# A change to a kernel

A Trainium2 kernel in raw Bass. Each change is traced through the code before it is run; then its result is given, and at the end why.

## The inputs

From the reference program:

~~~python
kernel_name = 'mk_gnn_resnorm_d2_gnn_r8_c708e9'
~~~

The reference program's inputs, by name, type and shape:

~~~text
x: float32 [12500, 128]
src: int32 [200000]
dst: int32 [200000]
edge_attr3_1x32: float32 [200000, 1, 32]
edge_type_5: int32 [200000]
edge_weight1: float32 [200000, 1]
L0_gnn_w1: float32 [640, 128]
L0_gnn_b1: float32 [640]
L0_gnn_g1: float32 [128]
L0_gnn_be1: float32 [128]
L0_gnn_w2: float32 [640, 128]
L0_gnn_b2: float32 [640]
L0_gnn_g2: float32 [128]
L0_gnn_be2: float32 [128]
L1_gnn_W_in: float32 [128, 128]
L1_gnn_Wf1: float32 [32, 128]
L1_gnn_bf1: float32 [128]
L1_gnn_Wf2: float32 [128, 128]
L1_gnn_bf2: float32 [128]
L1_gnn_Wo1: float32 [128, 128]
L1_gnn_bo1: float32 [128]
L1_gnn_Wo2: float32 [128, 128]
L1_gnn_bo2: float32 [128]
~~~

## The kernel

This version passes the check below. Parts that the changes do not touch are left out, as marked.

~~~python
import numpy as np
import concourse.bass as bass
from concourse import mybir
from contextlib import ExitStack
N, E, D, T, RBF = 12500, 200000, 128, 5, 32
EPS = 1e-5
P = 128
TD = T * D
WINDOW = 128
GROUP_TILES = 4
GROUP_EDGES = GROUP_TILES * P
HALF_TILES = 2 * GROUP_TILES
ITER_TILES = 2 * HALF_TILES
COLS_HALF = HALF_TILES * P
ITERS = -(-E // (ITER_TILES * P))
HALVES = 2 * ITERS + 2
TILES = ITERS * ITER_TILES
GATHER_SLOTS = 4
PAIRS = ITERS // 2
COLS = TILES + GATHER_SLOTS * HALF_TILES
GROUPS = TILES // GROUP_TILES
RANGE_PARTS = GROUPS // GROUP_TILES
BLOCKS = -(-N // P)
NPAD = BLOCKS * P
WIDE = 512
WIDE_STEPS = -(-N // WIDE)
CHUNKS = -(-NPAD // WIDE)
# ... lines 28 to 31 left out
SLOTS = 6
OUT_SLOTS = 8
TRANS_ITERS = BLOCKS // SLOTS
LOOP4Y = (CHUNKS - 1) // 4
HIGH = BLOCKS
HOT = GROUP_TILES * HIGH
ROW = D + 16
STEP_SLOTS = 8
HOT_SLOTS = 4
FIRST_ITERS = 56
GROUPS_IN = [FIRST_ITERS * GROUP_TILES, GROUPS - FIRST_ITERS * GROUP_TILES]
STEPS_IN = [g + BLOCKS - 1 for g in GROUPS_IN]
# ... lines 44 to 49 stand in the diff
STEP_COLS = STEPS + 7
FAR = 1.0e6
EXP_LN_SET = 6
assert ITERS % 2 == 0 and FIRST_ITERS % 2 == 0 and CHUNK_ITERS % 2 == 0
assert X_COLS * X_PARTS == N and X_COLS % BN_CHUNK == 0 and GROUPS % 4 == 0
assert FIRST_STEPS >= STEPS_IN[0] and FIRST_STEPS <= WIDE and HOT <= WIDE and 4 * LOOP4Y == CHUNKS - 1
def gnn_program(nc, dram, out):
    f32, bf16, i32, i16 = mybir.dt.float32, mybir.dt.bfloat16, mybir.dt.int32, mybir.dt.int16
    ALU, ACT, AX = mybir.AluOpType, mybir.ActivationFunctionType, mybir.AxisListType
    ds = bass.ds
    ctx = ExitStack()
    with ctx:
        def sb(name, shape, dt=f32):
            return ctx.enter_context(nc.sbuf_tensor(name, shape, dt))
        def pb(name, shape):
            return ctx.enter_context(nc.psum_tensor(name, shape, f32))
        def sem(name):
            return ctx.enter_context(nc.semaphore(name))
        table = [nc.dram_tensor(f"messages_{i}", (NPAD, TD), f32).ap() for i in range(2)]
        htable = nc.dram_tensor("h_in", (NBUF, D), f32).ap()
        x1_rows = nc.dram_tensor("x1_rows", (CHUNKS * P, WIDE), f32).ap()
        sorted_rows = nc.dram_tensor("sorted_rows", (TILES * P, ROW), f32).ap()
        dst_rows = nc.dram_tensor("dst_rows", (RANGE_PARTS + 1, 4 * GROUP_EDGES), i16).ap()
        base_dram = nc.dram_tensor("group_base", (RANGE_PARTS, 4), i32).ap()
        span_dram = nc.dram_tensor("group_span", (RANGE_PARTS, 4), i32).ap()
        buf_x = sb("buf_x", [P, NBUF])
        buf_a = sb("buf_a", [P, NBUF])
        src_idx = sb("src_idx", [P, COLS], i32)
        msg_idx = sb("msg_idx", [P, COLS], i32)
        dst_local = sb("dst_local", [P, COLS])
        cutoff = sb("cutoff", [P, COLS])
        base_row = sb("base_row", [1, GROUPS + 4], i32)
        base_bc = sb("base_bc", [P, GROUPS], i32)
        span_bc = sb("span_bc", [P, GROUPS], i32)
        flag_f = sb("flag_f", [P, 1])
        flag_i = sb("flag_i", [P, 1], i32)
        idx_stage = sb("idx_stage", [P, GATHER_SLOTS, HALF_TILES], i32)
        edge_rows = sb("edge_rows", [P, 2 * HALF_TILES * ROW])
        onehot = sb("onehot", [P, 2, HALF_TILES, WINDOW])
        work = sb("work", [P, 10 * WIDE])
        x_onehot = sb("x_onehot", [P, GROUP_TILES, WIDE])
        x_rem = sb("x_rem", [P, GROUP_TILES])
# ... lines 92 to 97 stand in the diff
        b_types = [sb(f"b_types_{i}", [P, TD]) for i in range(2)]
        gamma = [sb(f"gamma_{i}", [P, 1]) for i in range(2)]
        beta = [sb(f"beta_{i}", [P, 1]) for i in range(2)]
        w_in = sb("w_in", [P, D])
        ident = sb("ident", [P, P])
        wf1 = sb("wf1", [RBF + 1, D])
        wf2 = sb("wf2", [P, D])
# ... lines 105 to 117 left out
        block_end_i = sb("block_end_i", [P, 1], i32)
# ... lines 119 to 128 left out
        ln_cols = msg_idx[:, 0:CHUNKS * 4 * 11].bitcast(f32)
# ... lines 130 to 132 left out
        half_cols = HALF_TILES * D
        gathered = [[c.rearrange("p (t n) -> p t n", t=HALF_TILES) for c in (
            edge_rows[:, 0:half_cols], edge_rows[:, half_cols:2 * half_cols],
            spare[:, at:at + half_cols], spare[:, at + half_cols:at + 2 * half_cols])]
            for spare, at in ((buf_x, 0), (buf_a, 3 * WIDE))]
        msg_rows = edge_rows[:, :].rearrange("p (h t n) -> p h t n", h=2, t=HALF_TILES)
        out_rows = work[:, 0:SLOTS * TD].rearrange("p (q n) -> p q n", q=SLOTS)
        stage5 = work[:, :].rearrange("p (a j n) -> p a j n", a=5, j=2)
        abs_z, relu_z, log_z, soft = (stage5[:, a] for a in range(4))
        high_hot = work[:, SLOTS * TD:SLOTS * TD + 2 * HOT].bitcast(bf16).rearrange("p (h j n) -> p h j n", h=2, j=2)
        picked = work[:, SLOTS * TD + 2 * HOT:SLOTS * TD + 3 * HOT]
        place_stage = work[:, SLOTS * TD + 3 * HOT:SLOTS * TD + 3 * HOT + 2 * HALF_TILES].rearrange("p (h t) -> p h t", h=2)
# ... lines 145 to 155 left out
        places = buf_a[:, 8320:8320 + COLS].bitcast(i32)
        cut_stage = buf_a[:, 10400:10400 + 2 * HALF_TILES].rearrange("p (h t) -> p h t", h=2)
# ... lines 158 to 161 left out
        step_group = dst_local[0:1, STEP_COLS:2 * STEP_COLS].bitcast(i32)
        step_column = src_high[0:1, 0:2 * STEP_COLS].bitcast(i32)
        x1_in = buf_a[:, 12 * WIDE:16 * WIDE].rearrange("p (q n) -> p q n", q=4)
        dst_groups = buf_a[0:RANGE_PARTS, 0:4 * GROUP_EDGES].bitcast(i32).rearrange("p (g n) -> p g n", g=4)
        dst_short = buf_a[0:RANGE_PARTS, 4 * GROUP_EDGES:6 * GROUP_EDGES].bitcast(i16)
        dst_tiles = onehot[:, :, :, :].rearrange("p h t n -> p (h t n)")[:, 0:COLS].bitcast(i32)
        src_split = onehot[:, :, :, :].rearrange("p h t n -> p (h t n)")[:, 0:COLS].bitcast(i32)
        type_tiles = edge_rows[:, 0:COLS].bitcast(i32)
# ... lines 170 to 172 left out
        iota_i = x_onehot[:, 0, :].bitcast(i32)
        range_f = x_onehot[0:RANGE_PARTS, 1, 0:8].rearrange("p (a g) -> p a g", a=2)
        range_i = x_onehot[0:RANGE_PARTS, 1, 8:16].bitcast(i32).rearrange("p (a g) -> p a g", a=2)
# ... lines 176 to 193 left out
        s_range_in, s_edges_in, s_const_in = sem("range_in"), sem("edges_in"), sem("const_in")
        s_x_in = [sem(f"x_in_{i}") for i in range(X_PARTS)]
        s_iota, s_setup = sem("iota_made"), sem("setup_step")
        s_short, s_short_out = sem("rows_shortened"), sem("short_rows_out")
        s_range_out, s_range_back = sem("range_stored"), sem("range_back")
        s_parts_in, s_bias_split = sem("bias_rows_in"), sem("bias_split")
        s_bn, s_bn_sd = [sem(f"bn_step_{i}") for i in range(2)], [sem(f"bn_sd_{i}") for i in range(2)]
# ... lines 201 to 207 stand in the diff
        s_gather = [[sem(f"gathered_{h}_{j}") for j in range(2)] for h in range(GATHER_SLOTS)]
        s_onehot = [sem(f"onehot_ready_{i}") for i in range(2)]
        s_agg = [sem(f"agg_ready_{i}") for i in range(2)]
        s_acc = [sem(f"acc_done_{i}") for i in range(2)]
        s_xoh = [sem(f"extra_onehot_{i}") for i in range(3)]
        s_xagg = [sem(f"extra_agg_{i}") for i in range(3)]
        s_xt_in = sem("x_chunk_in")
# ... lines 215 to 217 left out
        s_hout = sem("h_rows_out")
# ... lines 219 to 225 left out
        s_x1out, s_x1_in = sem("x1_out"), [sem(f"x1_in_{q}") for q in range(4)]
# ... lines 227 to 235 left out
        s_scat = [[sem(f"scattered_{h}_{j}") for j in range(2)] for h in range(2)]
        s_go = sem("scatter_turn")
        s_xh_in = sem("extra_h_in")
        s_step_in = [sem(f"step_rows_in_{q}") for q in range(STEP_SLOTS)]
        s_cleared, s_step_hot, s_seg, s_added = sem("sums_cleared"), sem("step_onehot"), sem("segment_ready"), sem("segment_added")
        s_fz, s_fact, s_fsoft, s_fo, s_fy, s_fst = (sem(n) for n in (
            "out_z_ready", "out_act_step", "out_soft_done", "out_ready", "out_y_done", "out_y_stats"))
        s_fin, s_fin_out = [sem(f"final_ready_{i}") for i in range(2)], [sem(f"final_out_{q}") for q in range(OUT_SLOTS)]
        block = ctx.enter_context(nc.Block())
# ... lines 245 to 250 stand in the diff
            for i in range(X_PARTS):
                part = slice(i * X_COLS, (i + 1) * X_COLS if i < X_PARTS - 1 else NPAD)
                sp.dma_start(buf_x[:, part], dram["xT"][:, part]).then_inc(s_x_in[i], 16)
            for t, name in ((gamma[0], "g1"), (beta[0], "be1"), (w_types[0], "w1T"), (gamma[1], "g2"),
                            (beta[1], "be2"), (w_types[1], "w2T"), (w_in, "W_in"), (wf2, "Wf2"),
                            (biases[:, 0], "bf2"), (biases[:, 1], "bo2"), (wo1, "Wo1"), (bo1, "bo1"), (wo2, "Wo2")):
                sp.dma_start(t[:, :], dram[name]).then_inc(s_const_in, 16)
            sp.dma_start(wf1[0:RBF, :], dram["Wf1"]).then_inc(s_const_in, 16)
            sp.dma_start(wf1[RBF:RBF + 1, :], dram["bf1"]).then_inc(s_const_in, 16)
            for t, name, n in ((b_types[0], "b1", TD), (b_types[1], "b2", TD)):
                sp.dma_start(t[:, :], dram[name].broadcast_to([P, n])).then_inc(s_const_in, 16)
            for t, name in ((type_tiles, "etype"), (src_idx[:, :], "src"), (dst_tiles, "dst"), (cutoff[:, :], "cutoff")):
                sp.dma_start(t, dram[name]).then_inc(s_edges_in, 16)
            dst_flat = dst_rows.rearrange("(o p) n -> o (p n)", o=1)
# ... lines 265 to 271 stand in the diff
                for n in range(TRANS_ITERS * SLOTS, BLOCKS):
                    store_messages(n, n % SLOTS)
                if rnd == 0:
# ... lines 275 to 280 stand in the diff
            def load_ends(h, half):
                sp.dma_start(dst_bc[:, h, :], dst_flat[0:1, ds(half * COLS_HALF, COLS_HALF)].broadcast_to([P, COLS_HALF])
# ... lines 283 to 289 stand in the diff
                sp.wait_ge(s_hrow, m + (1 + SLOT2))
                sp.dma_start(htable[ds(m * WIDE, WIDE), :].rearrange("(b p) n -> p b n", p=P),
                             h_rows.rearrange("p (b n) -> p b n", b=4)).then_inc(s_hout, 16)
                sp.wait_ge(s_x1, m + (1 + SLOT2))
                sp.dma_start(x1_rows[ds(m * P, P), :], x1_stage).then_inc(s_x1out, 16)
            load_x(0)
# ... lines 296 to 301 stand in the diff
                store_chunk(m)
            def load_windows(h, bases):
                for j in range(2):
                    sp.dma_start(h_win[:, h, j, :], htable[ds(bases[j], WINDOW), :]).then_inc(s_win_in[h], 16)
            def load_bases(r):
                return nc.values_load_multi_w_load_instructions(
                    base_row[0:1, ds(r * 4, 4)], engines=[mybir.EngineType.SP], min_val=0, max_val=N - WINDOW,
                    skip_runtime_bounds_check_because="computed as a minimum with N - WINDOW")[1]
            bases = load_bases(0)
            flag = nc.sync.value_load(flag_i[0:1, 0:1], min_val=0, max_val=1)
# ... lines 312 to 314 left out
            def last_chunk():
                store_chunk(CHUNKS_IN)
                sp.wait_ge(s_hout, 16 * CHUNKS + 16)
                sp.wait_ge(s_x1out, 16 * CHUNKS + 16)
            def load_steps(k, j, n, used):
                groups = nc.values_load_multi_w_load_instructions(
                    step_group[0:1, ds(k, 4)], engines=[mybir.EngineType.SP], min_val=0,
                    max_val=(GROUPS - 1) * GROUP_EDGES, skip_runtime_bounds_check_because="computed from the sorted places")[1]
# ... lines 323 to 328 left out
            def refill(beyond):
                def refill_step(r, adding):
                    bases = load_bases(r + 1)
                    for h in range(2):
                        if adding:
                            load_steps((r - (FIRST_ITERS + 1)) * STEP_SLOTS + 4 * h, 4 * h, 4,
                                       (r - (FIRST_ITERS + 1)) * STEP_SLOTS + 1)
                        if beyond:
                            with sp.Fori(0, 2) as j:
                                with sp.Fori(0, BLOCKS) as b:
                                    step = ((r * 2 + h) * 2 + j) * BLOCKS + b
# ... lines 340 to 348 left out
                with sp.Fori(0, FIRST_ITERS + 1) as r:
                    refill_step(r, False)
                sp.wait_ge(s_table, 10)
                for h in range(2):
                    for j in range(2):
                        sp.wait_ge(s_scat[h][j], 64 * FIRST_ITERS)
                with sp.Fori(FIRST_ITERS + 1, ITERS) as r:
# ... lines 356 to 360 left out
            with sp.Else():
                sp.wait_ge(s_hout, 16 * CHUNKS_IN + 16)
# ... lines 363 to 365 left out
            for h in range(2):
                sp.wait_ge(s_f_in[h], 16 * (ITERS + 1))
                sp.wait_ge(s_edge_in[h], 16 * (ITERS + 1))
                sp.wait_ge(s_win_in[h], 32 * (ITERS + 1))
            for h in range(2):
                for j in range(2):
                    sp.wait_ge(s_scat[h][j], 64 * ITERS)
# ... lines 373 to 389 left out
            def store_rows(m, q, count):
                sp.wait_ge(s_fin[q % 2], count)
                sp.dma_start(out[ds(m * WIDE, WIDE), :].rearrange("(b p) n -> p b n", p=P),
                             final_rows[:, q, :].rearrange("p (b n) -> p b n", b=4)).then_inc(s_fin_out[q], 16)
# ... lines 394 to 401 left out
                sp.wait_ge(s_x1_in[q], 16 * len(range(q, CHUNKS, 4)))
            for q in range(OUT_SLOTS):
                sp.wait_ge(s_fin_out[q], 16 * (len(range(q, CHUNKS, OUT_SLOTS)) + 1))
        @block.gpsimd
        def _(pool):
            nc.gpsimd.iota(iota_i, [[1, WIDE]], base=0, channel_multiplier=0).then_inc(s_iota, 1)
            nc.gpsimd.iota(part_i[:, :], [[0, 1]], base=0, channel_multiplier=1).then_inc(s_iota, 1)
# ... lines 409 to 423 stand in the diff
            nc.gpsimd.tensor_tensor(dst_groups, dst_groups,
                                    range_i[:, 0, :].unsqueeze(2).broadcast_to([RANGE_PARTS, 4, GROUP_EDGES]),
                                    ALU.subtract).then_inc(s_short, 1)
            pool.wait_ge(s_short, 1)
            nc.gpsimd.tensor_copy(dst_short.rearrange("p (g n) -> p g n", g=4), dst_groups).then_inc(s_short, 1)
            pool.wait_ge(s_range_out, 32)
            base_flat = base_dram.rearrange("(o p) g -> o (p g)", o=1)
# ... lines 431 to 434 left out
            pool.wait_ge(s_short, 2)
            nc.gpsimd.dma_start(dst_rows[0:RANGE_PARTS, :], dst_short).then_inc(s_short_out, 16)
            nc.gpsimd.dma_start(dst_rows[RANGE_PARTS:RANGE_PARTS + 1, :], dst_short[0:1, :]).then_inc(s_short_out, 16)
            pool.wait_ge(s_short_out, 32)
            nc.gpsimd.memset(buf_a[:, :], 0.0).then_inc(s_clear[0], 1)
            for rnd in range(2):
                if rnd == 1:
# ... lines 442 to 448 stand in the diff
                    pool.wait_ge(s_tagged, r * 2 + (h + 1))
                    for j in range(2):
                        pool.wait_ge(s_msg, r * 4 + (2 * h + j + 1 + SLOT2))
                        pool.sem_inc(s_go, 1)
                        for t in range(j * GROUP_TILES, (j + 1) * GROUP_TILES):
                            nc.gpsimd.indirect_dma_start(
                                sorted_rows, bass.IndirectOffsetOnAxis(ap=idx_stage[:, h, t:t + 1], axis=0),
                                msg_rows[:, h, t, :], None,
                            ).then_inc(s_scat[h][j], 16)
            with pool.Fori(0, ITERS) as r:
                scatter_rows(r)
        @block.scalar
        def _(act):
            for rnd in range(2):
# ... lines 463 to 465 left out
                act.wait_ge(s_bn[rnd], N // BN_CHUNK + 5)
                def normalised(n, j):
                    act.wait_ge(s_mm_done[rnd], n + 1)
                    nc.scalar.activation(h_stage[:, j % 2, :], feat[:, ds(n * P, P)], ACT.Relu,
                                         bias=bn_shift[:, 0:1], scale=bn_scale[:, 0:1]).then_inc(s_h_ready[rnd], 1)
                with act.Fori(0, TRANS_ITERS) as r:
                    for j in range(SLOTS):
# ... lines 473 to 478 stand in the diff
                for b in range(4):
                    tile = slice(b * P, (b + 1) * P)
                    nc.scalar.activation(squares[:, tile], ps_xrows[:, tile], ACT.Square,
                                         accum_out=square_sum[:, b:b + 1]).then_inc(s_sq, 1)
                act.wait_ge(s_sq, m * 4 + 4)
                act.wait_ge(s_rsd, m + SLOT2)
                nc.scalar.activation(sd, square_sum, ACT.Sqrt, scale=1.0 / D, bias=eps_col[:, 0:1]).then_inc(s_sd, 1)
# ... lines 486 to 508 left out
            nc.scalar.add_instruction(mybir.InstLoadActFuncSet(
                name=nc.get_next_instruction_name(), engine=mybir.EngineType.Activation, act_func_set_id=EXP_LN_SET))
            softplus_half(0)
            with act.Fori(0, ITERS) as r:
# ... lines 513 to 524 left out
            def copy_y(m, s):
                act.wait_ge(s_fo, m + (1 + SLOT2))
                act.sem_inc(s_turn_act, 1)
# ... lines 528 to 540 left out
            def normalise(m, q, stored):
                act.wait_ge(s_fin_out[q], stored)
                act.sem_inc(s_turn_act, 1)
# ... lines 544 to 555 left out
        def _(dve):
            chain_sem, chain_at = None, 0
            def begin_chain(s, at=0):
                nonlocal chain_sem, chain_at
                chain_sem, chain_at = s, at
# ... lines 561 to 565 left out
            begin_chain(s_setup)
# ... lines 567 to 573 left out
            link(nc.vector.tensor_scalar(limits[:, 0:1], limits[:, 2:3], float(WIDE), float(-WIDE * (CHUNK_ITERS - 1)),
# ... lines 575 to 582 left out
            def set_up():
                begin_chain(s_setup, RANGE_LINKS + 1)
                dve.wait_ge(s_edges_in, 64)
                link(nc.vector.scalar_tensor_tensor(out=msg_idx[:, :], in0=src_idx[:, :], scalar=float(T), in1=type_tiles,
                                                    op0=ALU.mult, op1=ALU.add))
                for h in range(GATHER_SLOTS):
                    stage_indices(0, h, h)
                dve.wait_ge(s_range_back, 48)
                link(nc.vector.tensor_tensor(dst_local[:, 0:TILES].rearrange("p (g t) -> p g t", t=GROUP_TILES),
                                             dst_tiles[:, 0:TILES].rearrange("p (g t) -> p g t", t=GROUP_TILES),
# ... lines 593 to 611 left out
                link(nc.vector.tensor_scalar(beyond_blocks[:, :], part_f[:, :], float(BLOCKS), float(2 * STEPS),
# ... lines 613 to 622 left out
                return nc.vector.value_load(flag_i[0:1, 0:1], min_val=0, max_val=1)
# ... lines 624 to 632 left out
                    begin_chain(s_bn[rnd], N // BN_CHUNK + 1)
                dve.wait_ge(s_bn_sd[rnd], 1)
                dve.wait_ge(s_const_in, 17 * 16)
                link(nc.vector.reciprocal(bn_tmp[:, 1:2], bn_tmp[:, 0:1]))
                link(nc.vector.tensor_tensor(bn_scale[:, :], gamma[rnd][:, :], bn_tmp[:, 1:2], ALU.mult))
                link(nc.vector.tensor_tensor(bn_tmp[:, 1:2], bn_scale[:, :], bn_mv[:, 0:1], ALU.mult))
                link(nc.vector.tensor_tensor(bn_shift[:, :], beta[rnd][:, :], bn_tmp[:, 1:2], ALU.subtract))
# ... lines 640 to 653 stand in the diff
            def build_onehot(p, it, h):
                shape = [P, HALF_TILES, WINDOW]
                nc.vector.tensor_tensor(
                    onehot[:, h, :, :], ps_iota.unsqueeze(1).broadcast_to(shape),
                    dst_local[:, ds(it * ITER_TILES + h * HALF_TILES, HALF_TILES)].unsqueeze(2).broadcast_to(shape),
                    ALU.is_equal).then_inc(s_onehot[p], 1)
            def build_high(p, it, h):
                shape = [P, HALF_TILES, HIGH]
                nc.vector.tensor_tensor(
                    high_hot[:, h, :, :].rearrange("p j (t n) -> p (j t) n", t=GROUP_TILES),
                    ps_iota[:, 0:HIGH].unsqueeze(1).broadcast_to(shape),
                    src_high[:, ds(it * ITER_TILES + h * HALF_TILES, HALF_TILES)].unsqueeze(2).broadcast_to(shape),
# ... lines 666 to 677 left out
            def keep_places(it, h, k):
                dve.wait_ge(s_placed, k * 2 + (2 + SLOT2))
                nc.vector.tensor_copy(places[:, ds(it * ITER_TILES + h * HALF_TILES, HALF_TILES)], place_stage[:, h, :]
# ... lines 681 to 687 left out
            def first_places():
                begin_chain(s_first, 2)
                by_tile, by_block = "p (t n) -> p n t", "p (n t) -> p n t"
                for i in range(2):
# ... lines 692 to 699 left out
                    end = block_end[:, i:i + 1]
                    link(nc.vector.tensor_reduce(end, end_column, AX.X, ALU.add))
                    link(nc.vector.tensor_copy(block_end_i[:, :], end))
                    link(nc.vector.tensor_scalar(block_end_i[:, :], block_end_i[:, :], 9, None, ALU.arith_shift_right))
                    link(nc.vector.tensor_copy(end, block_end_i[:, :]))
                    link(nc.vector.scalar_tensor_tensor(out=end, in0=end, scalar=1.0, in1=part_f[:, :],
                                                        op0=ALU.add, op1=ALU.add))
                    link(nc.vector.tensor_tensor(end, end, beyond_blocks[:, :], ALU.add))
# ... lines 708 to 713 left out
            def step_table():
                begin_chain(s_table)
                dve.wait_ge(s_steps, 2)
                for i in range(2):
                    n, first = (FIRST_STEPS, STEPS_IN[1])[i], i * FIRST_STEPS
                    at, group = window_at[:, first:first + n], step_group[0:1, first:first + n]
                    link(nc.vector.tensor_scalar(at, ps_steps[i], float(P), float(NPAD - P), ALU.mult, ALU.min))
                    link(nc.vector.tensor_copy(step_column[0:1, first:first + n], at[0:1, :]))
# ... lines 722 to 728 left out
            def accumulate(p, acc, r, h, j, bases):
# ... lines 730 to 732 left out
                at = acc[:, ds(bases[2 * h + j], WINDOW)]
                nc.vector.tensor_tensor(at, at, ps_agg[j], ALU.add).then_inc(s_acc[p], 1)
            def beyond_window(p, acc, r, h):
                for j in range(2):
# ... lines 737 to 748 left out
                    with dve.Fori(0, WIDE_STEPS) as b:
# ... lines 750 to 758 left out
                        at = acc[:, ds(b * WIDE, WIDE)]
                        nc.vector.tensor_tensor(at, at, ps_extra[:, :], ALU.add)
                    nc.vector.drain()
            def load_bases(r):
                return nc.values_load_multi_w_load_instructions(
                    base_row[0:1, ds(r * 4, 4)], engines=[mybir.EngineType.DVE], min_val=0, max_val=N - WINDOW,
                    skip_runtime_bounds_check_because="computed as a minimum with N - WINDOW")[1]
# ... lines 766 to 774 left out
            def scale_rows(m):
# ... lines 776 to 781 left out
                dve.wait_ge(s_hout, m * 16 + 16)
# ... lines 783 to 786 left out
                dve.wait_ge(s_x1out, m * 16 + 16)
                nc.vector.tensor_tensor(x1_stage.rearrange(blocks, b=4), ps_xrows.rearrange(blocks, b=4), by_row,
                                        ALU.mult).then_inc(s_x1, 1)
            def round_half(p, acc, r, u, h, i, bases, beyond):
# ... lines 791 to 799 left out
                if beyond:
# ... lines 801 to 803 left out
                stage_indices(p, k + GATHER_SLOTS, 2 * u + h)
            def round_loop(p, acc, first, end, i, beyond):
                with dve.Fori(first // 2, end // 2) as r2:
                    for u in range(2):
                        r = r2 * 2 + u
                        bases = load_bases(r)
                        for h in range(2):
                            round_half(p, acc, r, u, h, i, bases, beyond)
            def count_beyond():
                round_loop(0, buf_a, 0, ITERS, 0, True)
# ... lines 814 to 816 left out
            def count_round():
                round_loop(0, buf_a, 0, CHUNK_ITERS, 0, False)
                with dve.Fori(CHUNK_ITERS // 2, PAIRS) as r2:
                    for u in range(2):
                        r = r2 * 2 + u
                        bases = load_bases(r)
                        dve.wait_ge(s_acc[0], r * 4 + SLOT2)
                        node_stats(1, buf_a, r - CHUNK_ITERS)
                        for h in range(2):
                            round_half(0, buf_a, r, u, h, 0, bases, False)
            def rank_beyond():
                round_loop(1, buf_x, 0, FIRST_ITERS, 0, True)
                round_loop(1, buf_x, FIRST_ITERS, ITERS, 1, True)
# ... lines 830 to 836 left out
            def chunk_step(r, u, first):
                m = r - CHUNK_ITERS
                bases = load_bases(r)
                if not first:
# ... lines 841 to 846 left out
            def rank_round():
                round_loop(1, buf_x, 0, FIRST_ITERS, 0, False)
                round_loop(1, buf_x, FIRST_ITERS, CHUNK_ITERS, 1, False)
                for u in range(2):
                    chunk_step(CHUNK_ITERS + u, u, u == 0)
                with dve.Fori(CHUNK_ITERS // 2 + 1, PAIRS) as r2:
                    for u in range(2):
                        chunk_step(r2 * 2 + u, u, False)
            def round_pass(p):
                dve.wait_ge(s_clear[p], 1)
                if p == 1:
                    for h in range(GATHER_SLOTS):
                        stage_indices(p, h, h)
                    nc.vector.memset(f_sb[RBF:RBF + 1, :, :, :], 1.0).then_inc(s_cut, 1)
                dve.wait_ge(s_row_ready[p], BLOCKS + SLOT3)
# ... lines 862 to 867 left out
                with dve.Else():
                    (count_round, rank_round)[p]()
            for c in range(N // BN_CHUNK):
                if c % (X_COLS // BN_CHUNK) == 0:
                    dve.wait_ge(s_x_in[c * BN_CHUNK // X_COLS], 16)
                node_stats(0, buf_x, c)
            batch_norm(0)
# ... lines 875 to 881 stand in the diff
            batch_norm(1)
            message_rows(1)
            first_places()
            round_pass(1)
            def soft_half(k):
                for j in range(2):
                    dve.wait_ge(s_act, k * 6 + (6 + j))
# ... lines 889 to 895 left out
            def stage_cutoff(it, h):
                nc.vector.tensor_copy(cut_stage[:, h, :],
                                      cutoff[:, ds(it * ITER_TILES + h * HALF_TILES, HALF_TILES)]).then_inc(s_cut, 1)
            def spread_beyond(r, h):
                with dve.Fori(0, 2) as j:
# ... lines 901 to 911 left out
                    with dve.Fori(0, BLOCKS) as b:
                        step = g * BLOCKS + b
# ... lines 914 to 919 left out
                        at = h_edge[:, ds(j, 1), :].rearrange("p o n -> p (o n)")
                        nc.vector.tensor_tensor(at, at, ps_w[0], ALU.add).then_inc(s_xadd, 1)
# ... lines 922 to 930 left out
            def load_columns(k):
                return nc.values_load_multi_w_load_instructions(
                    step_column[0:1, ds(k, 4)], engines=[mybir.EngineType.DVE], min_val=0, max_val=NPAD - P,
                    skip_runtime_bounds_check_because="computed from the sorted places")[1]
            def add_segment(k, q, column, bank):
                dve.wait_ge(s_seg, k + (1 + STEP_SLOTS))
                dve.wait_ge(s_added, k + SLOT2)
                at = buf_x[:, ds(column, P)]
                nc.vector.tensor_tensor(at, at, ps_seg[bank], ALU.add).then_inc(s_added, 1)
            def convolution_step(r, first, beyond, adding=False, last_turn=False):
                for h in range(2):
                    k = r * 2 + h
                    if adding:
                        turn = r - (FIRST_ITERS + 1)
# ... lines 945 to 958 left out
                    if beyond:
                        spread_beyond(r, h)
                    dve.wait_ge(s_cut, k + 3)
                    if not first:
# ... lines 963 to 965 left out
                    nc.vector.tensor_copy(msg_rows[:, h, :, D],
                                          src_idx[:, ds(r * ITER_TILES + h * HALF_TILES, HALF_TILES)]).then_inc(s_tagged, 1)
# ... lines 968 to 990 left out
            dve.wait_ge(s_placed_out, 2 * ITERS + SLOT2)
            dve.wait_ge(s_zeroed, CHUNKS)
            def convolution(beyond):
                convolution_step(0, True, beyond)
# ... lines 995 to 998 left out
                with dve.Fori(1, FIRST_ITERS + 1) as r:
                    convolution_step(r, False, beyond)
                step_onehot(0, 0, 16)
                step_onehot(1, 1, 16)
                with dve.Fori(FIRST_ITERS + 1, ITERS - 1) as r:
                    convolution_step(r, False, beyond, True)
                convolution_step(ITERS - 1, False, beyond, True, True)
# ... lines 1006 to 1058 left out
            def normalise(m, q, stored):
                dve.wait_ge(s_fin_out[q], stored)
# ... lines 1061 to 1065 left out
            with dve.Fori(0, CHUNKS // OUT_SLOTS) as r:
                for q in range(0, OUT_SLOTS, 2):
                    normalise(r * OUT_SLOTS + q, q, r * 16 + 16)
            for m in range(CHUNKS // OUT_SLOTS * OUT_SLOTS, CHUNKS, 2):
                normalise(m, m % OUT_SLOTS, 16 * (m // OUT_SLOTS + 1))
        @block.tensor
        def _(pe):
# ... lines 1073 to 1083 stand in the diff
                pe.sem_inc(s, SLOT2)
            for s in (s_act, s_fact, s_xagg[2], s_xadd):
                pe.sem_inc(s, 1)
            pe.sem_inc(s_seg, STEP_SLOTS)
            pe.wait_ge(s_const_in, 17 * 16)
            def transform(rnd):
                def transform_block(n, j):
# ... lines 1091 to 1096 left out
                with pe.Fori(0, TRANS_ITERS) as r:
                    for j in range(SLOTS):
                        transform_block(r * SLOTS + j, j)
                for n in range(TRANS_ITERS * SLOTS, BLOCKS):
                    transform_block(n, n)
            def rank_edges(k, h, j, i):
                pe.wait_ge(s_hot[1], k + 1)
                pe.wait_ge(s_passed, k * 2 + (j + SLOT2))
                nc.tensor.matmul(ps_total, ones_b[:, :], high_hot[:, h, j, :], start=True, stop=True)
                nc.tensor.matmul(ps_places, ident[:, :], first_place[:, i, :], start=True, stop=False)
                nc.tensor.matmul(ps_places, earlier[:, :], high_hot[:, h, j, :], start=False, stop=True).then_inc(s_ranked, 1)
            def count_blocks(k, h, i):
                pe.wait_ge(s_hot[0], k + 1)
# ... lines 1110 to 1116 stand in the diff
                    if j and between:
                        between()
# ... lines 1119 to 1125 stand in the diff
                        last = nc.tensor.matmul(ps_agg[j], rows_in_slot[:, j * GROUP_TILES + t, :], onehot[:, h, j * GROUP_TILES + t, :],
                                                start=(t == 0), stop=(t == GROUP_TILES - 1))
                    last.then_inc(s_agg[p], 1)
                if p == 0:
                    count_blocks(r * 2 + h, h, i)
                if beyond:
                    for j in range(2):
                        g = r * 4 + (2 * h + j)
                        with pe.Fori(0, WIDE_STEPS) as b:
                            pe.wait_ge(s_xoh[p], g * WIDE_STEPS + b + 1)
                            for t in range(GROUP_TILES):
                                last = nc.tensor.matmul(ps_extra[:, :], rows_in_slot[:, j * GROUP_TILES + t, :], x_onehot[:, t, :],
                                                        start=(t == 0), stop=(t == GROUP_TILES - 1))
                            last.then_inc(s_xagg[p], 1)
            def mean(m):
                pe.wait_ge(s_y, m + 1)
                pe.wait_ge(s_yc, m + SLOT2)
                nc.tensor.matmul(ps_mean, ones_d[:, :], buf_x[:, ds(m * WIDE, WIDE)], start=True, stop=True
                                 ).then_inc(s_mean, 1)
            def rows(m):
                pe.wait_ge(s_yc, m + (1 + SLOT2))
                pe.wait_ge(s_hrow, m + SLOT2)
                pe.wait_ge(s_x1, m + SLOT2)
                for b in range(4):
                    tile = slice(b * P, (b + 1) * P)
                    nc.tensor.matmul(ps_hrows[:, tile], centred[:, tile], w_in[:, :], start=True, stop=True)
# ... lines 1152 to 1184 stand in the diff
                    pe.wait_ge(s_setup, RANGE_LINKS + 21)
                    pe.wait_ge(s_parts_in, 48)
                    flag = nc.tensor.value_load(flag_i[0:1, 0:1], min_val=0, max_val=1)
                else:
                    pe.wait_ge(s_first, 20)
                with pe.If(flag > 0):
                    if rnd == 0:
# ... lines 1192 to 1199 left out
            mean(CHUNKS_IN)
            rows(CHUNKS_IN)
# ... lines 1202 to 1215 left out
            def convolution_step(r, beyond, adding):
                for h in range(2):
# ... lines 1218 to 1227 left out
                    if adding:
                        turn = r - (FIRST_ITERS + 1)
# ... lines 1230 to 1233 left out
                    if beyond:
                        with pe.Fori(0, 2) as j:
                            with pe.Fori(0, BLOCKS) as b:
                                step = (k * 2 + j) * BLOCKS + b
# ... lines 1238 to 1246 left out
                    for j in range(2):
                        pe.wait_ge(s_soft, k * 2 + (j + 1 + SLOT2))
                        pe.wait_ge(s_msg, k * 2 + (j - 1 + SLOT2))
                        if beyond:
                            pe.wait_ge(s_xadd, (k * 2 + 2) * BLOCKS + 1)
# ... lines 1252 to 1260 left out
            def convolution(beyond):
                convolution_step(0, beyond, False)
# ... lines 1263 to 1267 left out
                with pe.Fori(1, FIRST_ITERS + 1) as r:
                    convolution_step(r, beyond, False)
                with pe.Fori(FIRST_ITERS + 1, ITERS) as r:
                    convolution_step(r, beyond, True)
# ... lines 1272 to 1275 left out
            pe.wait_ge(s_hcopy, 4 * ITERS + SLOT2)
# ... lines 1277 to 1306 left out
def kernel(**inputs):
    import concourse.bacc as bacc
    from concourse.bass_utils import run_bass_kernel_spmd
    def tiles(name, padding=0):
        a = np.asarray(inputs[name]).reshape(E)
        return np.ascontiguousarray(np.pad(a, (0, COLS * P - E), constant_values=padding).reshape(COLS, P).T)
# ... lines 1313 to 1315 left out
    arrays = {
        "xT": np.ascontiguousarray(x.T),
        "src": tiles("src", NPAD - 1), "dst": tiles("dst"), "etype": tiles("edge_type_5"), "cutoff": tiles("edge_weight1"),
        "dst_groups": np.pad(dst, (0, GROUPS * GROUP_EDGES - E), mode="edge").reshape(RANGE_PARTS, 4 * GROUP_EDGES),
        "src_groups": np.pad(np.asarray(inputs["src"]), (0, GROUPS * GROUP_EDGES - E), constant_values=NPAD - 1
# ... lines 1321 to 1325 left out
    for i in (1, 2):
        arrays[f"w{i}T"] = np.ascontiguousarray(np.asarray(inputs[f"L0_gnn_w{i}"]).T)
# ... lines 1328 to 1341 left out
~~~

## The check

Each version is built for the chip and then run in the instruction-level simulator with its race detector on. The run must end, and the outputs must be finite and agree with the reference within bounds. A version can fail by a data race, a semaphore race, a deadlock, NaN or inf, wrong values, a read of memory that it has not written, or a refusal by the build. The simulator fills memory that was never written with NaN and refuses most reads of bytes that still belong to an earlier tile.

## Change 1, to the kernel above

~~~diff
--- before.py
+++ after.py
@@ -44,6 +44,10 @@
 BESIDE = ITERS - FIRST_ITERS - 1
 CHUNKS_IN = CHUNKS - 1
 CHUNK_ITERS = ITERS - CHUNKS_IN
+PARTS = ((0, FIRST_ITERS), (FIRST_ITERS, ITERS))
+HELPED = [PAIRS, CHUNK_ITERS // 2]
+HELP_ROWS = P // 2
+HELP_TILE = HALF_TILES - 1
 FIRST_STEPS = BESIDE * STEP_SLOTS
 STEPS = FIRST_STEPS + STEPS_IN[1]
 STEP_LOOPS = (STEPS_IN[1] - 2) // STEP_SLOTS
@@ -92,6 +96,7 @@
         h_stage = sb("h_stage", [P, 2, P])
         ones_d = sb("ones_d", [P, P])
         iota_f = sb("iota_f", [P, WIDE])
+        help_idx = [sb(f"help_idx_{e}", [1, HELP_ROWS], i32) for e in range(2)]
         part_i = sb("part_i", [P, 1], i32)
         part_f = sb("part_f", [P, 1])
         w_types = [sb(f"w_types_{i}", [P, TD]) for i in range(2)]
@@ -201,7 +206,10 @@
         s_h_ready = [sem(f"h_ready_{i}") for i in range(2)]
         s_mm_done = [sem(f"transform_done_{i}") for i in range(2)]
         s_row_ready = [sem(f"rows_ready_{i}") for i in range(2)]
-        s_row_out = [[sem(f"rows_out_{i}_{q}") for q in range(SLOTS)] for i in range(2)]
+        s_row_out = [sem(f"rows_out_{q}") for q in range(SLOTS)]
+        row_stores = [16 * len(range(q, BLOCKS, SLOTS)) for q in range(SLOTS)]
+        s_help_idx = [sem(f"help_idx_in_{e}") for e in range(2)]
+        s_help = [[[sem(f"help_rows_in_{p}_{i}_{e}") for e in range(2)] for i in range(2)] for p in range(2)]
         s_clear = [sem(f"acc_cleared_{i}") for i in range(2)]
         s_turn = [sem(f"gather_turn_{i}") for i in range(2)]
         s_idx = [sem(f"idx_ready_{i}") for i in range(3)]
@@ -245,6 +253,31 @@
         SLOT2 = 2
         SLOT3 = 3
         RANGE_LINKS = 11
+        def load_help_indices(queue, e, pair):
+            column = msg_idx[e * HELP_ROWS:(e + 1) * HELP_ROWS, ds(pair * (TILES // PAIRS) + (TILES // PAIRS - 1), 1)]
+            with nc.allow_non_contiguous_dma(reason="one index of each partition"):
+                queue.dma_start(help_idx[e][:, :], column).then_inc(s_help_idx[e], 16)
+        def gather_by_queue(queue, e, p, engine):
+            for q in range(SLOTS):
+                queue.wait_ge(s_row_out[q], (p + 1) * row_stores[q] + 16)
+            source = table[p].rearrange("n (t d) -> (n t) d", t=T)
+            queue.wait_ge(s_setup, RANGE_LINKS + 2)
+            queue.wait_ge(s_help_idx[e], p * 16 * (HELPED[0] + 1))
+            load_help_indices(queue, e, 0)
+            for i, (first, end) in enumerate(PARTS):
+                with queue.Fori(first // 2, min(end // 2, HELPED[p])) as r:
+                    queue.wait_ge(s_help_idx[e], r * 16 + 16 * (1 + p * (HELPED[0] + 1)))
+                    queue.wait_ge(s_idx[p], r * GATHER_SLOTS + GATHER_SLOTS)
+                    queue.sem_inc(s_turn[p], 1)
+                    for n in range(0, HELP_ROWS, 4):
+                        row = nc.values_load_multi_w_load_instructions(
+                            help_idx[e][0:1, n:n + 4], engines=[engine], min_val=0, max_val=NPAD * T - 1,
+                            skip_runtime_bounds_check_because="a row of the table by the ranges of src and etype")[1]
+                        for k in range(4):
+                            at = e * HELP_ROWS + n + k
+                            queue.dma_start(gathered[p][GATHER_SLOTS - 1][at:at + 1, HELP_TILE, :],
+                                            source[ds(row[k], 1), :]).then_inc(s_help[p][i][e], 16)
+                    load_help_indices(queue, e, r + 1)
         @block.sync
         def _(sp):
             sp.dma_start(dst_groups, dram["dst_groups"].rearrange("p (g n) -> p g n", g=4)).then_inc(s_range_in, 16)
@@ -265,7 +298,7 @@
             for rnd in range(2):
                 def store_messages(n, q):
                     sp.wait_ge(s_row_ready[rnd], n + (1 + SLOT3))
-                    sp.dma_start(table[rnd][ds(n * P, P), :], out_rows[:, q, :]).then_inc(s_row_out[rnd][q], 16)
+                    sp.dma_start(table[rnd][ds(n * P, P), :], out_rows[:, q, :]).then_inc(s_row_out[q], 16)
                 with sp.Fori(0, TRANS_ITERS) as r:
                     for q in range(SLOTS):
                         store_messages(r * SLOTS + q, q)
@@ -275,6 +308,7 @@
                     sp.wait_ge(s_bias_split, 5)
                     for i in range(3):
                         sp.dma_start(bias_rows[i:i + 1, :, :], bias_parts[0:1, i, :, :]).then_inc(s_parts_in, 16)
+                    gather_by_queue(sp, 0, 0, mybir.EngineType.SP)
             def load_attributes(h, half):
                 sp.dma_start(f_sb[0:RBF, h, :, :], dram["attr"][ds(half * (2 * RBF), 2 * RBF), :]
                              .rearrange("(j r) n -> r j n", j=2)).then_inc(s_f_in[h], 16)
@@ -283,7 +317,7 @@
                              ).then_inc(s_edge_in[h], 16)
             sp.wait_ge(s_short_out, 32)
             for q in range(SLOTS):
-                sp.wait_ge(s_row_out[1][q], 16 * (len(range(q, BLOCKS, SLOTS)) + 1))
+                sp.wait_ge(s_row_out[q], 2 * row_stores[q] + 16)
             def load_x(m):
                 sp.dma_start(x_in, dram["xT"][:, ds(m * WIDE, WIDE)]).then_inc(s_xt_in, 16)
             def store_chunk(m):
@@ -296,6 +330,7 @@
             for h in range(2):
                 load_attributes(h, h)
                 load_ends(h, h)
+            gather_by_queue(sp, 0, 1, mybir.EngineType.SP)
             with sp.Fori(0, CHUNKS_IN) as m:
                 sp.wait_ge(s_y, m + 1)
                 load_x(m + 1)
@@ -409,15 +444,18 @@
             def gather_pass(p, source, last_wait):
                 for s, v in last_wait:
                     pool.wait_ge(s, v)
-                with pool.Fori(0, ITERS // 2) as r:
-                    for h in range(GATHER_SLOTS):
-                        pool.wait_ge(s_idx[p], r * GATHER_SLOTS + (h + 1))
-                        pool.sem_inc(s_turn[p], 1)
-                        for t in range(HALF_TILES):
-                            nc.gpsimd.indirect_dma_start(
-                                gathered[p][h][:, t, :], None, source,
-                                bass.IndirectOffsetOnAxis(ap=idx_stage[:, h, t:t + 1], axis=0),
-                            ).then_inc(s_gather[h][t // GROUP_TILES], 16)
+                for first, end, helped in ((0, HELPED[p], True), (HELPED[p], PAIRS, False)):
+                    if first < end:
+                        with pool.Fori(first, end) as r:
+                            for h in range(GATHER_SLOTS):
+                                pool.wait_ge(s_idx[p], r * GATHER_SLOTS + (h + 1))
+                                pool.sem_inc(s_turn[p], 1)
+                                by_queues = helped and h == GATHER_SLOTS - 1
+                                for t in range(HELP_TILE if by_queues else HALF_TILES):
+                                    nc.gpsimd.indirect_dma_start(
+                                        gathered[p][h][:, t, :], None, source,
+                                        bass.IndirectOffsetOnAxis(ap=idx_stage[:, h, t:t + 1], axis=0),
+                                    ).then_inc(s_gather[h][t // GROUP_TILES], 16)
             pool.wait_ge(s_setup, RANGE_LINKS)
             nc.gpsimd.dma_start(base_dram, range_i[:, 0, :]).then_inc(s_range_out, 16)
             nc.gpsimd.dma_start(span_dram, range_i[:, 1, :]).then_inc(s_range_out, 16)
@@ -442,7 +480,7 @@
                     pool.wait_ge(s_closed, 2)
                     nc.gpsimd.memset(buf_x[:, :], 0.0).then_inc(s_clear[1], 1)
                 gather_pass(rnd, table[rnd].rearrange("n (t d) -> (n t) d", t=T),
-                            [(s_row_out[rnd][q], 16 * (len(range(q, BLOCKS, SLOTS)) + 1)) for q in range(SLOTS)])
+                            [(s_row_out[q], (rnd + 1) * row_stores[q] + 16) for q in range(SLOTS)])
             def scatter_rows(r):
                 for h in range(2):
                     pool.wait_ge(s_idx[2], r * 2 + (h + 1))
@@ -473,6 +511,7 @@
                         normalised(r * SLOTS + j, j)
                 for n in range(TRANS_ITERS * SLOTS, BLOCKS):
                     normalised(n, n)
+                gather_by_queue(act, 1, rnd, mybir.EngineType.Activation)
             def deviation(m):
                 act.wait_ge(s_rows, m + (1 + SLOT2))
                 act.wait_ge(s_sd, m + SLOT2)
@@ -640,14 +679,14 @@
             def message_rows(rnd):
                 def add_bias(n, q, stored):
                     dve.wait_ge(s_mm_done[rnd], n + (1 + SLOT2))
-                    dve.wait_ge(s_row_out[rnd][q], stored)
+                    dve.wait_ge(s_row_out[q], stored)
                     nc.vector.tensor_tensor(out_rows[:, q, :], ps_a[q % 3][:, 0:TD], b_types[rnd][:, :],
                                             ALU.add).then_inc(s_row_ready[rnd], 1)
                 with dve.Fori(0, TRANS_ITERS) as r:
                     for q in range(SLOTS):
-                        add_bias(r * SLOTS + q, q, r * 16 + 16)
+                        add_bias(r * SLOTS + q, q, r * 16 + (rnd * row_stores[q] + 16))
                 for n in range(TRANS_ITERS * SLOTS, BLOCKS):
-                    add_bias(n, n % SLOTS, 16 * (n // SLOTS + 1))
+                    add_bias(n, n % SLOTS, 16 * (n // SLOTS + 1) + rnd * row_stores[n % SLOTS])
             def stage_indices(p, half, slot):
                 rows = msg_idx if p < 2 else places
                 nc.vector.tensor_copy(idx_stage[:, slot, :], rows[:, ds(half * HALF_TILES, HALF_TILES)]).then_inc(s_idx[p], 1)
@@ -875,7 +914,7 @@
             message_rows(0)
             flag = set_up()
             for q in range(SLOTS):
-                dve.wait_ge(s_row_out[0][q], 16 * (len(range(q, BLOCKS, SLOTS)) + 1))
+                dve.wait_ge(s_row_out[q], row_stores[q] + 16)
             round_pass(0)
             dve.wait_ge(s_acc[0], GROUPS + SLOT2)
             node_stats(1, buf_a, CHUNKS_IN)
@@ -1073,11 +1112,9 @@
             for rnd in range(2):
                 pe.sem_inc(s_mm_done[rnd], SLOT2)
                 pe.sem_inc(s_row_ready[rnd], SLOT3)
-                for q in range(SLOTS):
-                    pe.sem_inc(s_row_out[rnd][q], 16)
             for p in range(2):
                 pe.sem_inc(s_acc[p], SLOT2)
-            for s in [s_hout, s_x1out] + s_fin_out:
+            for s in [s_hout, s_x1out] + s_row_out + s_fin_out:
                 pe.sem_inc(s, 16)
             for s in (s_yc, s_sd, s_rsd, s_rows, s_x1, s_hrow, s_soft, s_fsoft, s_msg, s_hcopy,
                       s_fz, s_fo, s_fy, s_added, s_count, s_passed, s_placed, s_placed_out):
@@ -1110,7 +1147,7 @@
                 for j in range(2):
                     last = nc.tensor.matmul(ps_counts[i], ones_b[:, :], high_hot[:, h, j, :], start=False, stop=False)
                 last.then_inc(s_count, 1)
-            def aggregate(p, r2, u, h, i, beyond, between=None):
+            def aggregate(p, r2, u, h, i, helped, beyond, between=None):
                 r = r2 * 2 + u
                 rows_in_slot = gathered[p][2 * u + h]
                 for j in range(2):
@@ -1119,7 +1156,15 @@
                     g = r * 4 + (2 * h + j)
                     if p == 1:
                         rank_edges(r * 2 + h, h, j, i)
-                    pe.wait_ge(s_gather[2 * u + h][j], r2 * (16 * GROUP_TILES) + 16 * GROUP_TILES * (1 + p * PAIRS))
+                    tiles = 16 * GROUP_TILES
+                    if 2 * (2 * u + h) + j < 2 * GATHER_SLOTS - 1:
+                        pe.wait_ge(s_gather[2 * u + h][j], r2 * tiles + tiles * (1 + p * PAIRS))
+                    elif helped:
+                        pe.wait_ge(s_gather[2 * u + h][j], r2 * (tiles - 16) + (tiles - 16) * (1 + p * PAIRS))
+                        for e in range(2):
+                            pe.wait_ge(s_help[p][i][e], r2 * (16 * HELP_ROWS) + 16 * HELP_ROWS * (1 - PARTS[i][0] // 2))
+                    else:
+                        pe.wait_ge(s_gather[2 * u + h][j], r2 * tiles + (tiles * (1 + PAIRS) - 16 * (PAIRS + HELPED[1])))
                     pe.wait_ge(s_onehot[p], r * 2 + (h + 1))
                     pe.wait_ge(s_acc[p], g + 1)
                     for t in range(GROUP_TILES):
@@ -1152,33 +1197,34 @@
                     last = nc.tensor.matmul(ps_xrows[:, tile], centred[:, tile], ident[:, :], start=True, stop=True)
                 last.then_inc(s_rows, 1)
             def count_round(beyond):
-                for i, (first, end) in enumerate(((0, FIRST_ITERS), (FIRST_ITERS, ITERS))):
+                for i, (first, end) in enumerate(PARTS):
                     pe.wait_ge(s_hot[0], 1)
                     nc.tensor.matmul(ps_counts[i], ident[:, :], first_place[:, i, :], start=True, stop=False)
                     with pe.Fori(first // 2, end // 2) as r2:
                         for u in range(2):
                             for h in range(2):
-                                aggregate(0, r2, u, h, i, beyond)
+                                aggregate(0, r2, u, h, i, True, beyond)
                     nc.tensor.matmul(ps_counts[i], ident[:, :], first_place[:, i, :], start=False, stop=True
                                      ).then_inc(s_closed, 1)
-            def rank_loop(first, end, i, beyond):
+            def rank_loop(first, end, i, helped, beyond):
                 with pe.Fori(first // 2, end // 2) as r2:
                     for u in range(2):
                         for h in range(2):
-                            aggregate(1, r2, u, h, i, beyond)
+                            aggregate(1, r2, u, h, i, helped, beyond)
             def rank_beyond():
-                rank_loop(0, FIRST_ITERS, 0, True)
-                rank_loop(FIRST_ITERS, ITERS, 1, True)
+                rank_loop(0, FIRST_ITERS, 0, True, True)
+                rank_loop(FIRST_ITERS, CHUNK_ITERS, 1, True, True)
+                rank_loop(CHUNK_ITERS, ITERS, 1, False, True)
                 with pe.Fori(0, CHUNKS_IN) as m:
                     mean(m)
                     rows(m)
             def rank_round():
-                rank_loop(0, FIRST_ITERS, 0, False)
-                rank_loop(FIRST_ITERS, CHUNK_ITERS, 1, False)
+                rank_loop(0, FIRST_ITERS, 0, True, False)
+                rank_loop(FIRST_ITERS, CHUNK_ITERS, 1, True, False)
                 with pe.Fori(CHUNK_ITERS // 2, PAIRS) as r2:
                     for u in range(2):
-                        aggregate(1, r2, u, 0, 1, False, lambda: mean(r2 * 2 + (u - CHUNK_ITERS)))
-                        aggregate(1, r2, u, 1, 1, False, lambda: rows(r2 * 2 + (u - CHUNK_ITERS)))
+                        aggregate(1, r2, u, 0, 1, False, False, lambda: mean(r2 * 2 + (u - CHUNK_ITERS)))
+                        aggregate(1, r2, u, 1, 1, False, False, lambda: rows(r2 * 2 + (u - CHUNK_ITERS)))
             for rnd in range(2):
                 transform(rnd)
                 if rnd == 0:
~~~

### Trace

1. Hunks in order.
- Constants: PARTS, HELPED, HELP_ROWS = 64, HELP_TILE = 7.
- SBUF: two `help_idx` tiles, [1, 64] i32.
- Semaphores: `s_row_out` falls from 12 to 6 and spans both rounds; `s_help_idx` (2) and `s_help` (8) are new, net +4.
- New helpers `load_help_indices` and `gather_by_queue`.
- SP: merged store semaphore; helper call after the round 0 stores, and again before the chunk loop.
- Pool: `gather_pass` is split, and slot 3 loses tile 7 while helped.
- Act: helper call at the end of each round.
- DVE: rebased `s_row_out` waits. PE: one seed of 16 per `s_row_out`, new waits in `aggregate`, split rank loops.

2. Numbers. ITERS = 98, TILES = 1568, PAIRS = 49, COLS = 1568 + 32 = 1600, CHUNKS = 25, CHUNK_ITERS = 74, HELPED = [49, 37], BLOCKS = 98. `row_stores` is 272 for q = 0, 1 and 256 otherwise.

3. Does the merged `s_row_out` still guard each `out_rows` slot? PE seeds 16. In round 0, `add_bias` waits r*16 + 16: 16 at r = 0 and 256 at r = 15. The tail n = 96 waits 16*17 = 272, the seed plus 16 stores. After round 0, q = 0 holds 288. Round 1 at r = 0 waits 272 + 16 = 288, so every round 0 store has landed. Its tail waits 272 + 272 = 544, the seed plus 33 stores. Readers wait (p+1)*row_stores + 16, that is 288 and 560, both exact. Each wait on q holds the next store back, so only one store per q is in flight. The Trainium skill's DMA page says that only the full count of 16 means landed, and these waits ask for full counts.

4. Is the helped index the right one? The column is pair*32 + 31. Slot 3 of a pair is half 4*pair + 3, whose tile 7 is (4*pair + 3)*8 + 7 = 32*pair + 31. Queue e takes partitions 64e to 64e+63 and writes row at = 64e + n + k of `gathered[p][3][at:at+1, 7, :]`. The two queues cover 128 disjoint rows and Pool covers tiles 0 to 6. The last prefetch of round 0 reads pair 49, column 1599 < 1600, written because `msg_idx[:, :]` is set over all COLS.

5. Who orders the write of `msg_idx` before the helper reads it? `begin_chain(s_setup, RANGE_LINKS + 1)` precedes the link that writes it, so that link takes the count to RANGE_LINKS + 2, the value the queue waits for. The body of `link` is not printed; the arithmetic agrees with the call.

6. Does `ln_cols` destroy indices? It aliases `msg_idx` columns 0 to 25*4*11 - 1 = 1099 and is used by the output stage, which follows the whole convolution. Round 1 helper loads below column 1100 are pairs 0 to 33. Each is waited through `s_help_idx` before its rows are fetched; PE waits for those rows before the pair's matmuls, and DVE accumulates after those. The last prefetch, pair 37, reads column 1215, outside the alias. No later wait on `s_help_idx` covers that one DMA; whether an unprinted alias reuses the column is not shown. It ends in `help_idx`, which nothing reads again.

7. `s_help_idx` counts. Round 0 makes 1 + 49 = 50 loads, 800. Round 1 first waits 16*50 = 800, loads again, and at r = 0 waits 16*51 = 816; at r = 28 it waits 16*79, after 50 + 29 loads. Exactly one load is outstanding at a time. Could load r + 1 overwrite values still being read? The register loads precede it on the same sequencer, and their values address DMAs issued before it, so the registers are filled first.

8. PE waits for slot 3, j = 1.
- Pool makes 3 increments of 16 per helped pair, 48. Round 0, r2 = 0: 48; r2 = 48: 48*49.
- Round 1, r2 = 0: 48*50.
- Unhelped r2 = 37: 37*64 + 64*50 - 16*86 = 4192. Actual: 86*48 + 64 = 4192. At r2 = 48: 4896, and 4192 + 11*64 = 4896.
- The other seven half-slots keep 64 per pair.

9. `s_help` counts. A pair gives 64*16 = 1024 per queue. For i = 0, r2 = 0 waits 1024 and r2 = 27 waits 28672. For i = 1, r2 = 28 waits 28*1024 + 1024*(1 - 28) = 1024. The helper's loops split at 28 as well, and round 1 stops at 37 in both programs. `rank_loop(FIRST_ITERS, CHUNK_ITERS, 1, True, ...)` covers 28 to 36 and the unhelped loop 37 to 48. Could a later pair's completions fill an earlier wait? Pair r + 1 is issued only after `s_idx[p]` reaches 4r + 8, and the slot 3 staging that makes it comes at the end of `round_half` for pair r, past the shown `s_gather`/`s_help` waits that feed its sums. Lines 791 to 799 are not printed, but Pool's reuse of the same slot rests on the same count.

10. Can a queue write the slot while other data lives there? Round 0 slot 3 is `buf_x[:, 1024:2048]`; the queue waits for all rows of the table, made after Act read that input. Round 1 slot 3 is `buf_a[:, 2560:3584]`; the doubled row counts follow the last transform read of `buf_a`. The short destination rows overlap 2560:3072, but Pool waits `s_short_out` 32 before clearing `buf_a`. The memset of `buf_x` waits for `s_closed` 2, after all round 0 matmuls.

11. Can SP or Act block something needed? In round 0 SP has issued its stores, constants and bias rows before the helper; its next work is round 1 stores, which need round 0 finished. Act's next work is round 1 normalisation. In round 1 SP stands before the loop that waits `s_y`; attributes and ends for both halves are already issued. Act's `deviation` first serves chunk 0, which begins at iteration 74, after the last helped pair 36. In the beyond variant the chunks run after all rank loops. No cycle appears.

12. `s_turn[p]` now gets increments from three engines. No printed line waits on it. A hidden waiter would be disturbed; none is shown.

13. Operands. The row DMAs are [1, 128] to [1, 128], 512 B, issued from SP and Act, which the Trainium skill's DMA page gives as the HWDGE issuers. The index load goes from [64, 1] to [1, 64]: equal counts, unequal shapes, one partition per dim 0 step on the source and one partition on the destination. The partition rule holds on both sides; whether the builder demands equal shapes is not shown. Added SBUF is 512 B per partition; the totals of SBUF and of the semaphores cannot be formed from the printed part.

14. Weighing. No count disagrees at first, middle or last trips, and the new accesses are ordered. The riskiest is the helper's write into slot 3 tile 7 against PE's read, closed by `queue.wait_ge(s_idx[p], r * GATHER_SLOTS + GATHER_SLOTS)` on one side and the `s_help` wait on the other. What remains is the builder's view of the [64, 1] to [1, 64] copy, the unwaited last prefetch and the hidden waiters. A pass is expected.

Verdict before the run: it passes the check (chance of passing: 75 in 100).

### Result

The version failed with a semaphore race.

~~~text
SemaphoreRace: The program ends on core 0 but no engine of the core is ordered after these semaphore increments. Wait for each on core 0 before the program ends (a plain Pool drain also waits for Pool's own DMAs):
  semaphore $133 help_idx_in_1: Activation (I-6037) (incremented it to 1408)
~~~

## Trying a fix

Step 6 found this fault: 1408 on help_idx_in_1 is the unwaited prefetch of pair 37, load 50 + 38 = 88 of 16 each, on Activation. A repair needs a full-count wait after the loops of gather_by_queue, which also covers SP's twin semaphore.

~~~diff
--- before.py
+++ after.py
@@ -279,4 +279,5 @@
                                             source[ds(row[k], 1), :]).then_inc(s_help[p][i][e], 16)
                     load_help_indices(queue, e, r + 1)
+            queue.wait_ge(s_help_idx[e], 16 * (HELPED[p] + 1 + p * (HELPED[0] + 1)))
         @block.sync
         def _(sp):
~~~

The new wait asks for 16 * 50 = 800 in round 0 and 16 * (38 + 50) = 1408 in round 1, exactly the loads issued, so each queue ends ordered after its last prefetch. It depends on no other engine, so no cycle arises. The message names only an end-of-program fault; a value comparison that may follow the race checks could still expose something else. That risk is small. Chance of passing: 90 in 100.

The patched version passed the check.

The run confirms that full-count waits after the helper's loops leave no end-of-program race; the patched version was not run on a chip. The patch cures the fault. In round 0 it also holds SP and Activation for the surplus load earlier than the entry wait did, giving up that overlap and making the entry wait redundant. "A repair needs a full-count wait" is too strong: skipping the surplus prefetch would also leave nothing open, untested.

## Why change 1 failed

The message gives the deciding rule: some engine must be ordered after every DMA's semaphore increment before the program ends, whether or not the data is read. The highest printed wait on `s_help_idx[e]`, at r = 36 of round 1, asks for 36*16 + 16*51 = 1392, one load short. The printed waits on `s_help_idx[0]` stop at the same count, yet the message lists only `help_idx_in_1`. Why SP's increment is not listed is not worked out here; the rule asks for order after an increment, which another path than a wait on its own count may give. Before the change Pool fetched tile 7 too, and the tensor engine's last `s_gather` wait asked for every increment of those gathers.

On a chip, harm is unlikely (not run): the surplus load only fills `help_idx`, which nothing reads afterwards, and the whole convolution follows.

The trace in hindsight. Step 6 had the fact in hand and dropped it. It assumed that an unread destination makes an unwaited completion harmless, and did not ask who is ordered after the increment itself. Step 7 checked the waits of round 1 only at r = 0 and r = 28; the wait at r = 36 covers the loads issued by then, and setting its 1392 against the final total of 1408 would have shown the gap from printed lines. The change's own entry wait for round 1 shows that round 0's surplus load was given a wait. Step 14 listed the prefetch among the leftovers and still forecast a pass. Its sentence "No count disagrees at first, middle or last trips" claims more than was done, since step 7 had not counted the last trip of `s_help_idx[e]`.

Step 9 also closed partly on "Pool's reuse of the same slot rests on the same count", which is reliance on the passing code, not a proof. The recounted numbers 4192, 4896 and 544 hold.

To carry over. When a change adds a prefetch that runs one trip past its loop, compare the semaphore's final total with its highest wait. A last DMA increment fails this check if no engine is ordered after it, by a wait that counts it or by another path, even if its data is never read.
